# A change to a kernel

A Trainium2 kernel in Tile for eight cores. Each change is traced through the code before it is run; then its result is given, and at the end why.

## The inputs

From the reference program:

~~~python
kernel_name = 'mk_xattn_seq_d2_seqx_r2_84c247'
~~~

The reference program's inputs, by name, type and shape, before any split over the cores:

~~~text
x: bfloat16 [8, 224, 512]
ctx_1024: bfloat16 [8, 750, 512]
L0_xattn_W_qkv: bfloat16 [1536, 512]
L0_xattn_b_qkv: bfloat16 [1536]
L0_xattn_W_o: bfloat16 [512, 512]
L0_xattn_b_o: bfloat16 [512]
L0_xattn_ln_gamma: bfloat16 [512]
L0_xattn_ln_beta: bfloat16 [512]
L1_xattn_Wq: bfloat16 [512, 512]
L1_xattn_bq: bfloat16 [512]
L1_xattn_Wk: bfloat16 [512, 512]
L1_xattn_bk: bfloat16 [512]
L1_xattn_Wv: bfloat16 [512, 512]
L1_xattn_bv: bfloat16 [512]
L1_xattn_Wo: bfloat16 [512, 512]
L1_xattn_bo: bfloat16 [512]
L1_xattn_gamma: bfloat16 [512]
L1_xattn_beta: bfloat16 [512]
~~~

## The kernel

This version passes the check below.

~~~python
import concourse.tile as tile
import concourse.bass as bass
from concourse import mybir
from concourse.masks import make_identity
def input_shard_spec():
    a = ("core_a", "core_b", "hbm")
    return {"x": (a, None, None), "ctx_1024": (a, None, None)}
KVN = [128, 128, 128, 128, 128, 110]
HALVES = [(0, 128), (128, 96)]
GROUPS = [(0, 1, 4, 5), (2, 3, 6, 7), (8, 9, 12, 13), (10, 11, 14, 15)]
SCALE = 1.0 / (32.0 ** 0.5)
def kernel(tc, ins, outs):
    nc = tc.nc
    bf = mybir.dt.bfloat16
    f32 = mybir.dt.float32
    AF = mybir.ActivationFunctionType
    ALU = mybir.AluOpType
    out = outs[0]
    import contextlib
    with contextlib.ExitStack() as es:
        sb = es.enter_context(tc.tile_pool(name="sbp", bufs=1))
        wk = es.enter_context(tc.tile_pool(name="wkp", bufs=2))
        ps_s = es.enter_context(tc.tile_pool(name="ps_s", bufs=2, space=bass.MemoryType.PSUM))
        ps_a = es.enter_context(tc.tile_pool(name="ps_a", bufs=1, space=bass.MemoryType.PSUM))
        ps_c = es.enter_context(tc.tile_pool(name="ps_c", bufs=1, space=bass.MemoryType.PSUM))
        ps_m = es.enter_context(tc.tile_pool(name="ps_m", bufs=2, space=bass.MemoryType.PSUM))
        ident = sb.tile([128, 128], bf, name="ident")
        make_identity(nc, ident[:])
        mhalf = sb.tile([128, 1], f32, name="mhalf")
        nc.gpsimd.memset(mhalf[:], -0.5)
        ctx_n = sb.tile([128, 6, 512], bf, name="ctx_n")
        x_n = sb.tile([128, 2, 512], bf, name="x_n")
        cx = ins["ctx_1024"]
        qkv = ins["L0_xattn_W_qkv"]
        c5 = cx[0, 0:640, :].rearrange("(k p) d -> p k d", p=128)
        wkn = sb.tile([128, 2, 512], bf, name="wkn")
        wqn = sb.tile([128, 2, 512], bf, name="wqn")
        wk_src = qkv[512:1024, :].rearrange("(t p) i -> p t i", p=128)
        wq_src = qkv[0:512, :].rearrange("(t p) i -> p t i", p=128)
        nc.sync.dma_start(out=wkn[:], in_=wk_src[:, 0:2, :])
        nc.sync.dma_start(out=ctx_n[:, 0:3, :], in_=c5[:, 0:3, :])
        nc.sync.dma_start(out=ctx_n[:, 3:5, :], in_=c5[:, 3:5, :])
        nc.sync.dma_start(out=ctx_n[:110, 5, :], in_=cx[0, 640:750, :])
        nc.sync.dma_start(out=wqn[:], in_=wq_src[:, 0:2, :])
        nc.sync.dma_start(out=x_n[:, 0, :], in_=ins["x"][0, 0:128, :])
        nc.sync.dma_start(out=x_n[:96, 1, :], in_=ins["x"][0, 128:224, :])
        biasA_n = sb.tile([12, 128], bf, name="biasA_n")
        biasB_n = sb.tile([16, 128], bf, name="biasB_n")
        def row(ap):
            return ap.rearrange("(t p) -> t p", p=128)
        nc.gpsimd.dma_start(out=biasA_n[:], in_=row(ins["L0_xattn_b_qkv"][:]))
        for i, nm in enumerate(["L1_xattn_bq", "L1_xattn_bk", "L0_xattn_ln_gamma", "L0_xattn_ln_beta"]):
            nc.gpsimd.dma_start(out=biasB_n[4 * i:4 * i + 4, :], in_=row(ins[nm][:]))
        BQ = [0, 12]
        BK = [4, 16]
        G0, B0 = 20, 24
        WT = {}
        def loadw(nm, ap):
            t = sb.tile([128, 4, 512], bf, name="wt_" + nm)
            nc.sync.dma_start_transpose(out=t[:], in_=ap)
            WT[nm] = t
        WT["k0"] = sb.tile([128, 4, 512], bf, name="wt_k0")
        WT["q0"] = sb.tile([128, 4, 512], bf, name="wt_q0")
        def bcast(nm, ap, eng=None):
            t = sb.tile([128, 512], bf, name=nm)
            (eng or nc.sync).dma_start(out=t[:], in_=ap.partition_broadcast(128))
            return t
        loadw("v0", qkv[1024:1536, :])
        bvb = [bcast("bvb0", ins["L0_xattn_b_qkv"][1024:1536])]
        nc.sync.dma_start_transpose(out=WT["k0"][:, :, 256:512], in_=qkv[768:1024, :])
        nc.sync.dma_start_transpose(out=WT["q0"][:, :, 256:512], in_=qkv[256:512, :])
        loadw("k1", ins["L1_xattn_Wk"][:, :])
        loadw("o0", ins["L0_xattn_W_o"][:, :])
        bob = [bcast("bob0", ins["L0_xattn_b_o"][:])]
        loadw("q1", ins["L1_xattn_Wq"][:, :])
        bvb.append(bcast("bvb1", ins["L1_xattn_bv"][:]))
        loadw("v1", ins["L1_xattn_Wv"][:, :])
        bob.append(bcast("bob1", ins["L1_xattn_bo"][:]))
        gb0 = bcast("gb0", ins["L0_xattn_ln_gamma"][:])
        bb0 = bcast("bb0", ins["L0_xattn_ln_beta"][:])
        loadw("o1", ins["L1_xattn_Wo"][:, :])
        gb1 = bcast("gb1", ins["L1_xattn_gamma"][:])
        bb1 = bcast("bb1", ins["L1_xattn_beta"][:])
        P = []
        for i in range(12):
            t = sb.tile([128, 2, 4, 128], bf, name=f"P{i}")
            P.append(t)
        pcount = [0]
        ctxT = sb.tile([128, 4, 768], bf, name="ctxT")
        xT = sb.tile([128, 4, 224], bf, name="xT")
        x1T = sb.tile([128, 4, 224], bf, name="x1T")
        biasT = sb.tile([128, 28], f32, name="biasT")
        KT = [sb.tile([128, 4, 768], bf, name=f"KT{l}") for l in range(2)]
        QT = [sb.tile([128, 4, 224], bf, name=f"QT{l}") for l in range(2)]
        V = [sb.tile([128, 6, 16, 33], bf, name=f"V{l}") for l in range(2)]
        for l in range(2):
            nc.gpsimd.memset(KT[l][:, :, 750:768], 0.0)
            nc.gpsimd.memset(V[l][:, :, :, 32:33], 1.0)
        def T(dst_ps, src, n):
            nc.tensor.transpose(dst_ps, src, ident[:n, :n])
        prot = [0]
        def pro_ps():
            order = [(ps_m, "m"), (ps_s, "s"), (ps_c, "c"), (ps_a, "av"), (ps_s, "s"), (ps_m, "m")]
            pool, tag = order[prot[0] % len(order)]
            prot[0] += 1
            return pool.tile([128, 4, 128], bf, name="ptr", tag=tag)
        def evac(dst, src, eng):
            if eng == 0:
                nc.vector.tensor_copy(dst, src)
            else:
                nc.scalar.copy(dst, src)
        def tr_ctx(k, eng):
            n = KVN[k]
            pt = pro_ps()
            for j in range(4):
                T(pt[:, j, :n], ctx_n[:n, k, j * 128:(j + 1) * 128], n)
            evac(ctxT[:, :, k * 128:k * 128 + n], pt[:, :, :n], eng)
        def tr_x(hf, eng):
            q0, qn = HALVES[hf]
            pt = pro_ps()
            for j in range(4):
                T(pt[:, j, :qn], x_n[:qn, hf, j * 128:(j + 1) * 128], qn)
            evac(xT[:, :, q0:q0 + qn], pt[:, :, :qn], eng)
        def tr_w(nm, src, t, eng):
            pt = pro_ps()
            for j in range(4):
                T(pt[:, j, :], src[:, t, j * 128:(j + 1) * 128], 128)
            evac(WT[nm][:, :, t * 128:(t + 1) * 128], pt[:], eng)
        def tr_bias(src, n, off):
            pt = ps_c.tile([128, 16], bf, name="ptb", tag="c")
            T(pt[:, :n], src[:, :], n)
            nc.vector.tensor_copy(biasT[:, off:off + n], pt[:, :n])
        def kproj(l, t, c):
            pk = ps_m.tile([128, 375], f32, name="pk", tag="m")
            for j in range(4):
                nc.tensor.matmul(pk[:], WT[f"k{l}"][:, j, t * 128:(t + 1) * 128],
                                 ctxT[:, j, c * 375:(c + 1) * 375], start=(j == 0), stop=(j == 3))
            nc.vector.tensor_scalar(KT[l][:, t, c * 375:(c + 1) * 375], pk[:],
                                    biasT[:, BK[l] + t:BK[l] + t + 1], None, op0=ALU.add)
        def vproj(l, k):
            n = KVN[k]
            pv = ps_m.tile([128, 16, 32], f32, name="pv", tag="m")
            for j in range(4):
                nc.tensor.matmul(pv[:n], ctxT[:, j, k * 128:k * 128 + n], WT[f"v{l}"][:, j, :],
                                 start=(j == 0), stop=(j == 3))
            nc.vector.tensor_tensor(V[l][:n, k, :, 0:32], pv[:n],
                                    bvb[l][:n].rearrange("p (h d) -> p h d", d=32), op=ALU.add)
        def qproj0(t):
            pq = ps_m.tile([128, 224], f32, name="pq", tag="m")
            for j in range(4):
                nc.tensor.matmul(pq[:], WT["q0"][:, j, t * 128:(t + 1) * 128], xT[:, j, :], start=(j == 0), stop=(j == 3))
            nc.vector.tensor_scalar(QT[0][:, t, :], pq[:], biasT[:, BQ[0] + t:BQ[0] + t + 1], None, op0=ALU.add)
        def qproj1(hf):
            q0, qn = HALVES[hf]
            pq = ps_c.tile([128, 4, 128], f32, name="pq1", tag="c")
            for t in range(4):
                for j in range(4):
                    nc.tensor.matmul(pq[:, t, :qn], WT["q1"][:, j, t * 128:(t + 1) * 128],
                                     x1T[:, j, q0:q0 + qn], start=(j == 0), stop=(j == 3))
            nc.vector.tensor_tensor(QT[1][:, :, q0:q0 + qn], pq[:, :, :qn],
                                    biasT[:, BQ[1]:BQ[1] + 4].unsqueeze(2).to_broadcast([128, 4, qn]), op=ALU.add)
        dens = sb.tile([128, 2, 2, 2, 8], f32, name="dens")
        res = {}
        pows = {}
        xr = {}
        ctxT_o = {(l, hf): sb.tile([128, 4, 128], bf, name=f"co{l}{hf}") for l in range(2) for hf in range(2)}
        def scores_unit(l, hf, gi, ui, loc):
            q0, qn = HALVES[hf]
            hs = GROUPS[gi]
            s = ps_s.tile([128, 2, 4, 128], f32, name="s", tag="s")
            p = P[pcount[0] % len(P)]
            pcount[0] += 1
            if ui < 2:
                seq = [(hs[2 * ui + b], k, b, k) for k in range(4) for b in range(2)]
            else:
                seq = [(hs[2 * r + b], 4 + i, b, 2 * r + i) for r in range(2) for i in range(2) for b in range(2)]
            for h, k, b, slot in seq:
                t, g = h // 4, h % 4
                nc.tensor.matmul(s[:, b, slot, :qn], KT[l][32 * g:32 * g + 32, t, k * 128:(k + 1) * 128],
                                 QT[l][32 * g:32 * g + 32, t, q0:q0 + qn], start=True, stop=True,
                                 tile_position=(32 * g, 0))
                loc[h, k] = (p, b, slot)
            nc.scalar.activation(p[:, :, :, :qn], s[:, :, :, :qn], AF.Exp, scale=SCALE)
        def av_group(l, hf, gi, loc, av):
            for h in GROUPS[gi]:
                for k in range(6):
                    p, b, slot = loc[h, k]
                    n = KVN[k]
                    nc.tensor.matmul(av[:, h % 8, :], p[:n, b, slot, :], V[l][:n, k, h, :], start=(k == 0), stop=(k == 5))
        def norm_part(l, hf, hb, av):
            q0, qn = HALVES[hf]
            d = dens[:qn, l, hf, hb, :]
            nc.vector.reciprocal(d, av[:qn, :, 32])
            cn = wk.tile([128, 8, 32], bf, name="cn", tag="cn")
            nc.vector.tensor_tensor(cn[:qn], av[:qn, :, 0:32], d.unsqueeze(2).to_broadcast([qn, 8, 32]), op=ALU.mult)
            pt = ps_c.tile([128, 2, 128], bf, name="ptc", tag="c")
            cf = cn[:].rearrange("p h d -> p (h d)")
            for j in range(2):
                T(pt[:, j, :qn], cf[:qn, j * 128:(j + 1) * 128], qn)
            nc.vector.tensor_copy(ctxT_o[l, hf][:, 2 * hb:2 * hb + 2, :qn], pt[:, :, :qn])
        def finish(l, hf):
            q0, qn = HALVES[hf]
            po = ps_c.tile([128, 512], f32, name="po", tag="c")
            for j in range(4):
                nc.tensor.matmul(po[:qn], ctxT_o[l, hf][:, j, :qn], WT[f"o{l}"][:, j, :], start=(j == 0), stop=(j == 3))
            y = wk.tile([128, 512], f32, name="y", tag="y")
            nc.vector.tensor_tensor(y[:qn], po[:qn], xr[l, hf][:qn], op=ALU.add)
            st = wk.tile([128, 6], f32, name="st", tag="st")
            nc.vector.bn_stats(st[:qn], y[:qn])
            mv = wk.tile([128, 2], f32, name="mv", tag="mv")
            nc.vector.bn_aggr(mv[:qn], st[:qn])
            ve = wk.tile([128, 1], f32, name="ve", tag="ve")
            nc.vector.tensor_scalar_add(ve[:qn], mv[:qn, 1:2], 1e-5)
            rs = wk.tile([128, 1], f32, name="rs", tag="rs")
            pows[l, hf] = nc.gpsimd.tensor_tensor(rs[:qn], ve[:qn], mhalf[:qn], op=ALU.pow)
            if l == 0:
                xh = wk.tile([128, 512], bf, name="xh", tag="xh")
                nc.vector.tensor_scalar(xh[:qn], y[:qn], mv[:qn, 0:1], rs[:qn], op0=ALU.subtract, op1=ALU.mult)
                pt = ps_c.tile([128, 4, 128], bf, name="ptx", tag="c")
                for j in range(4):
                    T(pt[:, j, :qn], xh[:qn, j * 128:(j + 1) * 128], qn)
                for j in range(4):
                    nc.vector.tensor_scalar(x1T[:, j, q0:q0 + qn], pt[:, j, :qn], biasT[:, G0 + j:G0 + j + 1],
                                            biasT[:, B0 + j:B0 + j + 1], op0=ALU.mult, op1=ALU.add)
                t = sb.tile([128, 512], f32, name=f"xr1_{hf}")
                nc.gpsimd.tensor_tensor(t[:qn], xh[:qn], gb0[:qn], op=ALU.mult)
                nc.gpsimd.tensor_tensor(t[:qn], t[:qn], bb0b[:qn], op=ALU.add)
                xr[1, hf] = t
            else:
                tt = wk.tile([128, 512], f32, name="tt", tag="tt")
                nc.vector.scalar_tensor_tensor(tt[:qn], y[:qn], mv[:qn, 0:1], gb1[:qn], op0=ALU.subtract, op1=ALU.mult)
                yo = sb.tile([128, 512], bf, name=f"yo{hf}")
                nc.vector.scalar_tensor_tensor(yo[:qn], tt[:qn], rs[:qn], bb1[:qn], op0=ALU.mult, op1=ALU.add)
                res[hf] = yo
        def attention(l, hf, fill):
            av = None
            pend = None
            def do_av(p):
                gi, loc = p
                nonlocal av
                if gi % 2 == 0:
                    av = ps_a.tile([128, 8, 33], f32, name="av", tag="av")
                av_group(l, hf, gi, loc, av)
                if gi % 2 == 1:
                    norm_part(l, hf, gi // 2, av)
            for gi in range(4):
                first = l == 0 and hf == 0 and gi == 0
                loc = g0loc if first else {}
                for ui in range(1 if first else 0, 3):
                    scores_unit(l, hf, gi, ui, loc)
                for f in fill.get(gi, []):
                    f()
                if pend is not None:
                    do_av(pend)
                pend = (gi, loc)
            for f in fill.get(4, []):
                f()
            do_av(pend)
        warm = sb.tile([128, 128], bf, name="warm")
        nc.vector.memset(warm[:], 0.5)
        wps = ps_a.tile([128, 128], f32, name="wps", tag="av")
        for _ in range(20):
            nc.tensor.matmul(wps[:], warm[:], warm[:], start=True, stop=True)
        tr_w("k0", wkn, 0, 0)
        tr_w("k0", wkn, 1, 1)
        for k in range(6):
            tr_ctx(k, k % 2)
        tr_bias(biasA_n, 12, 0)
        kproj(0, 0, 0)
        kproj(0, 0, 1)
        tr_w("q0", wqn, 0, 1)
        tr_x(0, 1)
        tr_x(1, 0)
        qproj0(0)
        g0loc = {}
        scores_unit(0, 0, 0, 0, g0loc)
        kproj(0, 1, 0)
        kproj(0, 1, 1)
        tr_w("q0", wqn, 1, 0)
        qproj0(1)
        for hf, (q0, qn) in enumerate(HALVES):
            t = sb.tile([128, 512], f32, name=f"xr0_{hf}")
            nc.gpsimd.tensor_tensor(t[:qn], x_n[:qn, hf, :], bob[0][:qn], op=ALU.add)
            xr[0, hf] = t
        bb0b = sb.tile([128, 512], f32, name="bb0b")
        nc.gpsimd.tensor_tensor(bb0b[:], bb0[:], bob[1][:], op=ALU.add)
        K = lambda l, t, c: (lambda: kproj(l, t, c))
        VV = lambda l, k: (lambda: vproj(l, k))
        attention(0, 0, {
            0: [lambda: tr_bias(biasB_n, 16, 12)] + [K(0, t, c) for t in (2, 3) for c in range(2)] + [lambda: qproj0(2), lambda: qproj0(3)],
            1: [VV(0, k) for k in range(6)],
        })
        attention(0, 1, {
            0: [lambda: finish(0, 0), K(1, 0, 0), K(1, 0, 1)],
            1: [K(1, 1, 0), K(1, 1, 1), lambda: qproj1(0)],
            2: [K(1, 2, 0), K(1, 2, 1)],
            3: [K(1, 3, 0), K(1, 3, 1)],
        })
        attention(1, 0, {
            0: [lambda: finish(0, 1), VV(1, 0), VV(1, 1), VV(1, 2)],
            1: [VV(1, 3), VV(1, 4), VV(1, 5)],
            2: [lambda: qproj1(1)],
        })
        attention(1, 1, {
            0: [lambda: finish(1, 0)],
        })
        finish(1, 1)
        evA = sb.tile([128, 8, 512], bf, name="evA")
        evB = sb.tile([128, 8, 512], bf, name="evB")
        for hf, ev in ((0, evA), (1, evB)):
            q0, qn = HALVES[hf]
            with tc.collective(replica_groups=[list(range(8))], shared_outs=[ev[:qn]], sems=1) as cc:
                (recv,) = cc.sems
                for sig in cc.barrier_signals:
                    tc.add_manual_dep(sig, pows[1, 0].ins.name, mybir.DependencyInfo(mybir.DependencyClass.NoSync, mybir.DependencyReason.DATA), reason="late")
                inc = cc.remote_dma_broadcast_einops(ev[:qn], res[hf][:qn], remote_sem=recv, repeat="R p f -> S p R f")
                cc.wait_inc(recv, inc, acquire=[ev[:qn]])
            nc.sync.dma_start(out=out[:, q0:q0 + qn, :].rearrange("b p f -> p b f"), in_=ev[:qn])
~~~

## The check

Each version is built for the chip and then run in the instruction-level simulator with its race detector on. The run must end, and the outputs must be finite and agree with the reference within bounds. A version can fail by a data race, a semaphore race, a deadlock, NaN or inf, wrong values, a read of memory that it has not written, or a refusal by the build. The simulator fills memory that was never written with NaN and refuses most reads of bytes that still belong to an earlier tile. Tile gives a tile its slot at its first write; tiles of one tag take their slots in the order in which the code first writes them, while other ready work may be reordered; a deadlock over slots is found when the kernel is built.

## Change 1, to the kernel above

~~~diff
--- before.py
+++ after.py
@@ -82,8 +82,10 @@
         gb1 = bcast("gb1", ins["L1_xattn_gamma"][:])
         bb1 = bcast("bb1", ins["L1_xattn_beta"][:])
         P = []
-        for i in range(12):
+        for i in range(16):
             t = sb.tile([128, 2, 4, 128], bf, name=f"P{i}")
+            if i >= 12:
+                nc.gpsimd.memset(t[:, :, :, 96:128], 0.0)
             P.append(t)
         pcount = [0]
         ctxT = sb.tile([128, 4, 768], bf, name="ctxT")
@@ -164,29 +166,39 @@
         pows = {}
         xr = {}
         ctxT_o = {(l, hf): sb.tile([128, 4, 128], bf, name=f"co{l}{hf}") for l in range(2) for hf in range(2)}
-        def scores_unit(l, hf, gi, ui, loc):
-            q0, qn = HALVES[hf]
-            hs = GROUPS[gi]
-            s = ps_s.tile([128, 2, 4, 128], f32, name="s", tag="s")
-            p = P[pcount[0] % len(P)]
-            pcount[0] += 1
-            if ui < 2:
-                seq = [(hs[2 * ui + b], k, b, k) for k in range(4) for b in range(2)]
+        def scores_step(l, hf, sg, kind):
+            q0, qn = HALVES[hf]
+            ss = [ps_s.tile([128, 2, 4, 128], f32, name=f"s{i}", tag="s") for i in range(2)]
+            pp = []
+            for i in range(2):
+                pp.append(P[pcount[0] % len(P)])
+                pcount[0] += 1
+            if kind < 2:
+                seq = [(2 * sg + kind, k, k) for k in range(4)]
             else:
-                seq = [(hs[2 * r + b], 4 + i, b, 2 * r + i) for r in range(2) for i in range(2) for b in range(2)]
-            for h, k, b, slot in seq:
-                t, g = h // 4, h % 4
-                nc.tensor.matmul(s[:, b, slot, :qn], KT[l][32 * g:32 * g + 32, t, k * 128:(k + 1) * 128],
-                                 QT[l][32 * g:32 * g + 32, t, q0:q0 + qn], start=True, stop=True,
-                                 tile_position=(32 * g, 0))
-                loc[h, k] = (p, b, slot)
-            nc.scalar.activation(p[:, :, :, :qn], s[:, :, :, :qn], AF.Exp, scale=SCALE)
-        def av_group(l, hf, gi, loc, av):
-            for h in GROUPS[gi]:
+                seq = [(2 * sg + r, 4 + i, 2 * r + i) for r in range(2) for i in range(2)]
+            for t, k, slot in seq:
+                for g in range(4):
+                    nc.tensor.matmul(ss[g // 2][:, g % 2, slot, :qn], KT[l][32 * g:32 * g + 32, t, k * 128:(k + 1) * 128],
+                                     QT[l][32 * g:32 * g + 32, t, q0:q0 + qn], start=True, stop=True,
+                                     tile_position=(32 * g, 0))
+                    loc[l, hf, 4 * t + g, k] = (pp[g // 2], g % 2, slot)
+            for i in range(2):
+                nc.scalar.activation(pp[i][:, :, :, :qn], ss[i][:, :, :, :qn], AF.Exp, scale=SCALE)
+        loc = {}
+        avt = {}
+        def av_tile(l, hf, t):
+            hb = t // 2
+            if t % 2 == 0:
+                avt[l, hf, hb] = ps_a.tile([128, 8, 33], f32, name="av", tag="av")
+            av = avt[l, hf, hb]
+            for h in range(4 * t, 4 * t + 4):
                 for k in range(6):
-                    p, b, slot = loc[h, k]
+                    p, b, slot = loc[l, hf, h, k]
                     n = KVN[k]
                     nc.tensor.matmul(av[:, h % 8, :], p[:n, b, slot, :], V[l][:n, k, h, :], start=(k == 0), stop=(k == 5))
+            if t % 2 == 1:
+                norm_part(l, hf, hb, av)
         def norm_part(l, hf, hb, av):
             q0, qn = HALVES[hf]
             d = dens[:qn, l, hf, hb, :]
@@ -232,30 +244,6 @@
                 yo = sb.tile([128, 512], bf, name=f"yo{hf}")
                 nc.vector.scalar_tensor_tensor(yo[:qn], tt[:qn], rs[:qn], bb1[:qn], op0=ALU.mult, op1=ALU.add)
                 res[hf] = yo
-        def attention(l, hf, fill):
-            av = None
-            pend = None
-            def do_av(p):
-                gi, loc = p
-                nonlocal av
-                if gi % 2 == 0:
-                    av = ps_a.tile([128, 8, 33], f32, name="av", tag="av")
-                av_group(l, hf, gi, loc, av)
-                if gi % 2 == 1:
-                    norm_part(l, hf, gi // 2, av)
-            for gi in range(4):
-                first = l == 0 and hf == 0 and gi == 0
-                loc = g0loc if first else {}
-                for ui in range(1 if first else 0, 3):
-                    scores_unit(l, hf, gi, ui, loc)
-                for f in fill.get(gi, []):
-                    f()
-                if pend is not None:
-                    do_av(pend)
-                pend = (gi, loc)
-            for f in fill.get(4, []):
-                f()
-            do_av(pend)
         warm = sb.tile([128, 128], bf, name="warm")
         nc.vector.memset(warm[:], 0.5)
         wps = ps_a.tile([128, 128], f32, name="wps", tag="av")
@@ -272,12 +260,6 @@
         tr_x(0, 1)
         tr_x(1, 0)
         qproj0(0)
-        g0loc = {}
-        scores_unit(0, 0, 0, 0, g0loc)
-        kproj(0, 1, 0)
-        kproj(0, 1, 1)
-        tr_w("q0", wqn, 1, 0)
-        qproj0(1)
         for hf, (q0, qn) in enumerate(HALVES):
             t = sb.tile([128, 512], f32, name=f"xr0_{hf}")
             nc.gpsimd.tensor_tensor(t[:qn], x_n[:qn, hf, :], bob[0][:qn], op=ALU.add)
@@ -286,24 +268,44 @@
         nc.gpsimd.tensor_tensor(bb0b[:], bb0[:], bob[1][:], op=ALU.add)
         K = lambda l, t, c: (lambda: kproj(l, t, c))
         VV = lambda l, k: (lambda: vproj(l, k))
-        attention(0, 0, {
-            0: [lambda: tr_bias(biasB_n, 16, 12)] + [K(0, t, c) for t in (2, 3) for c in range(2)] + [lambda: qproj0(2), lambda: qproj0(3)],
-            1: [VV(0, k) for k in range(6)],
-        })
-        attention(0, 1, {
-            0: [lambda: finish(0, 0), K(1, 0, 0), K(1, 0, 1)],
-            1: [K(1, 1, 0), K(1, 1, 1), lambda: qproj1(0)],
-            2: [K(1, 2, 0), K(1, 2, 1)],
-            3: [K(1, 3, 0), K(1, 3, 1)],
-        })
-        attention(1, 0, {
-            0: [lambda: finish(0, 1), VV(1, 0), VV(1, 1), VV(1, 2)],
-            1: [VV(1, 3), VV(1, 4), VV(1, 5)],
-            2: [lambda: qproj1(1)],
-        })
-        attention(1, 1, {
-            0: [lambda: finish(1, 0)],
-        })
+        QF = lambda t: (lambda: qproj0(t))
+        F = lambda l, hf: (lambda: finish(l, hf))
+        fill = {
+            0: [lambda: tr_w("q0", wqn, 1, 0), K(0, 1, 0), K(0, 1, 1), QF(1)],
+            1: [VV(0, 0), VV(0, 1), lambda: tr_bias(biasB_n, 16, 12)],
+            2: [K(0, 2, 0), K(0, 2, 1), QF(2)],
+            3: [K(0, 3, 0), K(0, 3, 1), QF(3)],
+            4: [VV(0, 2), VV(0, 3)],
+            5: [VV(0, 4), VV(0, 5)],
+            6: [K(1, 0, 0)],
+            7: [K(1, 0, 1)],
+            8: [F(0, 0), K(1, 1, 0)],
+            9: [K(1, 1, 1)],
+            10: [lambda: qproj1(0), K(1, 2, 0)],
+            11: [K(1, 2, 1)],
+            12: [K(1, 3, 0), K(1, 3, 1)],
+            13: [F(0, 1), VV(1, 0), VV(1, 1)],
+            14: [VV(1, 2), VV(1, 3)],
+            15: [VV(1, 4), VV(1, 5)],
+            16: [lambda: qproj1(1)],
+            20: [F(1, 0)],
+        }
+        steps = [(l, hf, sg, kind) for l in range(2) for hf in range(2) for sg in range(2) for kind in (0, 2, 1)]
+        pend = []
+        for i, (l, hf, sg, kind) in enumerate(steps):
+            scores_step(l, hf, sg, kind)
+            for f in fill.get(i, []):
+                f()
+            n = 0 if i < 5 else (2 if len(pend) > 2 else 1)
+            for _ in range(n):
+                if pend:
+                    av_tile(*pend.pop(0))
+            if kind == 2:
+                pend.append((l, hf, 2 * sg))
+            elif kind == 1:
+                pend.append((l, hf, 2 * sg + 1))
+        while pend:
+            av_tile(*pend.pop(0))
         finish(1, 1)
         evA = sb.tile([128, 8, 512], bf, name="evA")
         evB = sb.tile([128, 8, 512], bf, name="evB")
~~~

### Trace

1. The diff in order.
 - P grows from 12 to 16 tiles of [128,2,4,128] bf16. P12..P15 get a gpsimd memset on columns 96:128.
 - `scores_unit` becomes `scores_step`. It takes two "s" PSUM tiles and two P tiles per step and loops g = 0..3 inside.
 - `av_group` becomes `av_tile`, four heads of one t per call. `loc` is now one dictionary keyed (l, hf, h, k).
 - `attention` is removed, as are the prologue calls `scores_unit(0, 0, 0, 0, g0loc)`, `kproj(0, 1, *)`, `tr_w("q0", wqn, 1, 0)` and `qproj0(1)`.
 - A flat list of 24 steps, a `fill` table and a `pend` queue take their place.

2. Space. Each P tile is 2·4·128·2 = 2048 B per partition, so four more add 8 KiB.
 - Large items in KiB: P 32; ctx_n 6; x_n, wkn, wqn 2 each; eight weights 32; ctxT 6; KT 12; V 2·6·16·33·2 B, about 12.4; QT, xT, x1T about 7; bias broadcasts 8 tiles at 1, so 8.
 - f32 xr and bb0b tiles add 10; co 4; yo 2; evA and evB 16; the wk pool about 13.
 - The total is near 167 KiB against about 208 KiB usable, so space is not a concern.

3. PSUM banks. An "s" tile is 2·4·128·4 = 4096 B, two banks. Two buffers take 4, "av" 1, "c" 1 and "m" 2, which makes 8, unchanged.
 - Question: do row tiles share a bank? The write is `ss[g // 2][:, g % 2, slot, :qn]`. Index g % 2 picks a 2 KiB half, so g = 0,1 take the two banks of ss[0] and g = 2,3 those of ss[1].
 - In kind 2 the slot is 2r+i, so g still fixes the bank. The Trainium skill's PSUM page says different row tiles must not access one bank at the same time. One bank per g meets that.

4. "s" slots. Each step first writes ss[0], then ss[1]. Each is released after its own Exp, which reads it into a P tile and waits on nothing later. The next step's tiles therefore get slots in turn, with no cycle. Every slot 0..3 is written in each kind: kinds 0 and 1 use k = 0..3, kind 2 uses 2r+i = 0..3. The Exp reads only `:qn`, which the matmuls wrote.

5. P contents. Step i uses P[2i mod 16] and the next one.
 - Steps 0..5 (hf 0, qn = 128) write P0..P11 in full. Steps 6 and 7 (hf 1, qn = 96) are the first use of P12..P15, and `p[:n, b, slot, :]` reads 128 columns. The added memset supplies columns 96:128, and 0:96 come from Exp.
 - gpsimd memset on SBUF is legal.

6. The queue by hand. Kinds run 0, 2, 1. A step runs scores, then fill, then pops, then appends.
 - i=1 appends (0,0,0); i=2 appends (0,0,1); i=4 appends (0,0,2).
 - i=5: length 3 gives n=2, popping t=0 and t=1; then t=3 is appended.
 - i=6: length 2 gives n=1, popping t=2.
 - i=7: pops t=3, appends (0,1,0). i=8: pops it, appends (0,1,1). i=9: pops that.
 - i=10: empty queue, appends (0,1,2). i=11: pops it, appends (0,1,3). i=12: pops that.
 - i=13: empty queue, appends (1,0,0). i=14: pops (1,0,0), appends (1,0,1). i=15: pops (1,0,1).

7. P reuse under this queue. Tile t=0 uses steps 0 and 1 and is read at i=5; step 8 is the first to rewrite P0. Tile t=3 uses steps 4 and 5 and is read at i=7; step 12 rewrites those. No read falls behind its overwrite.

8. Layer 0 producers. Step 0 needs KT[0] and QT[0] at t=0, done in the prologue.
 - Step 1 (kind 2, t=0,1) needs t=1: fill 0 runs tr_w, K(0,1,0), K(0,1,1), QF(1).
 - Step 3 needs t=2, from fill 2; step 4 needs t=3, from fill 3.
 - V[0] k = 0..5 is written by fills 1, 4 and 5. The first pop is at i=5, after fill 5 in the same trip. All six blocks exist.

9. Finishes and layer 1 scores. F(0,0) at fill 8 needs hb 0 (norm at i=5) and hb 1 (norm at i=7): present. `tr_bias(biasB_n, 16, 12)` at fill 1 precedes K(1,*) at fill 6. qproj1(0) at 10 follows F(0,0). F(0,1) at 13 follows the pop at i=12. KT[1] t=0,1 come from fills 6..9, t=2 from 10 and 11, t=3 from 12; step 16 is the first to need t=3. qproj1(1) at 16 precedes step 18. F(1,0) at 20 follows (1,0,3), popped at i=18.

10. V[1] producers. Fill lines: `13: [F(0, 1), VV(1, 0), VV(1, 1)]`, `14: [VV(1, 2), VV(1, 3)]`, `15: [VV(1, 4), VV(1, 5)]`.
 - Question: are all six blocks written before the first layer 1 av_tile? By step 6 that call runs at i=14, after fill 14. Its loop is `for k in range(6)`, with rhs `V[l][:n, k, h, :]`, so it reads V[1] at k=4 and k=5 for heads 0..3.
 - Before that point V[1] k=4,5 have only column 32, from `memset(V[l][:, :, :, 32:33], 1.0)`. Columns 0:32 are written by vproj(1,4) and vproj(1,5), called one trip later.
 - Could the scheduler put the writes first? They are traced after the read, so Tile orders them behind it as write after read. The read therefore comes first on every schedule.
 - Could `n` be 0 at i=14? `n = 0 if i < 5 else (2 if len(pend) > 2 else 1)` gives 1, and pend holds (1,0,0). The read happens.
 - V[1] has its own bufs=1 slot, so the bytes were never written by anything. The simulator has NaN there.

11. Remaining places. The last pops, i=15 onward, find V[1] complete. The collective code and its `pows[1, 0]` dependence are unchanged, and F(1,0) at step 20 sets that key before use.

12. Weighing. Banks, slots, P reuse and layer 0 order hold. The certain fault is the av matmul of (1,0,0) at i=14, which reads 32 columns per head of V[1] blocks 4 and 5 before any write. It is expected to surface as a read of unwritten memory, with NaN spreading into the layer 1 output of the first half if the read is let through.

Verdict before the run: it reads memory that it has not written, or goes out of bounds (chance of passing: 3 in 100).

### Result

The version read memory that it had not written, or went out of bounds.

~~~text
concourse.bass_interp.WorkerFailure: Worker process crashed during simulation: 1 (exit code 1), 2 (exit code 1), 3 (exit code 1), 4 (exit code 1), 5 (exit code 1), 6 (exit code 1), 7 (exit code 1), 8 (exit code 1)
Worker 1 raised RuntimeError: Attempt to read data for sbuf tensor V1_198 (id: 55) accessed memory that's partially uninitialized
(The other workers' errors are in this exception's `raised`, and on stderr.)
~~~

## Trying a fix

Step 10 already found this. The message's V1_198 is V[1], the second tile of the V list. The `av_tile` of (1, 0, 0), run at i=14, needs blocks 0 to 5, but fill 15 writes blocks 4 and 5. The repair moves both projections into fill 14.

~~~diff
--- before.py
+++ after.py
@@ -286,6 +286,5 @@
             12: [K(1, 3, 0), K(1, 3, 1)],
             13: [F(0, 1), VV(1, 0), VV(1, 1)],
-            14: [VV(1, 2), VV(1, 3)],
-            15: [VV(1, 4), VV(1, 5)],
+            14: [VV(1, 2), VV(1, 3), VV(1, 4), VV(1, 5)],
             16: [lambda: qproj1(1)],
             20: [F(1, 0)],
~~~

All six blocks of V[1] are now written by fills 13 and 14, before the pop at i=14. No tile is added; four consecutive projections share the two "m" buffers, each released by its own vector add. Key 15 falls back to `fill.get(i, [])`. The other producers, recounted, precede their readers, so a fault hidden behind this one would have to lie in the later layer 1 steps or the output exchange, which looks unlikely. Chance of passing: 91 in 100.

The patched version passed the check.

The pass confirms that the four projections in fill 14 come before every layer 1 read of `V[1]`; the patched version was not run on a chip. The patch cures the fault and adds no wait by declaration. It gives up the spread of the projections: fill 15 is empty and fill 14 holds four. Fill 13 could have taken the last two as well, or the first layer 1 pop could have waited for step 15.

## Why change 1 failed

A matmul's read needs a write traced before it; the rule comes from the message and the code. Before the change, `attention(1, 0, ...)` ran its fills 0 and 1, with all six `vproj` calls, ahead of its first `do_av`. A chip would not be spared: by the code, the matmul would read whatever those SBUF bytes held, so its output would be wrong (inferred, not run).

The trace in hindsight. The forecast of the failure was right, and steps 6 and 10 decided it; both hold on a recount of the queue. The P reuse conclusion of step 7 and the layer 0 producers of step 8 also recount. Step 7 has one slip that changes nothing: step 12 rewrites only step 4's tiles, P8 and P9, and step 13 rewrites step 5's tiles, P10 and P11. Step 2 has another: it puts the `wk` pool at about 13 KiB, where its tiles come to about 11.5 KiB in two buffers, so the total is about 165 KiB and still fits. The first run stopped before the collective; the patched version ran through it and passed. The bank argument of step 3 rests on the code.

To carry over. When work is rescheduled through a queue and a table of fills, run the queue by hand to the first consumer of each layer and check that every block it loops over has been written by code traced before that read. Here a pop may rely on a fill of its own step or an earlier one, while the scores of a step run before its fill and need the prologue or an earlier step's fill.
